# A change to a kernel

A Trainium2 kernel in Tile for eight cores. Each change is traced through the code before it is run; then its result is given, and at the end why.

## The inputs

From the reference program:

~~~python
kernel_name = 'mk_seq_preln_d1_jaxref_r8_99ad74'
_drawn_inputs = setup_float32
def setup_float32(seed: int=0):
    np.random.seed(seed)
    _w = jnp.asarray
    def _L0_attn_setup():
        import jax, jax.numpy as jnp
        import numpy as np
        import math
        HIDDEN = 512
        NUM_HEADS = 32
        HEAD_DIM = HIDDEN // NUM_HEADS
        SCALE = 1.0 / HEAD_DIM
        def _alibi_slopes(n_heads: int) -> np.ndarray:
            cp2 = 2 ** math.floor(math.log2(n_heads))
            base = 2 ** (-2 ** (-(math.log2(cp2) - 3)))
            slopes = base ** np.arange(1, cp2 + 1, dtype=np.float32)
            if cp2 != n_heads:
                extra_base = 2 ** (-2 ** (-(math.log2(2 * cp2) - 3)))
                n_rem = min(cp2, n_heads - cp2)
                extra = extra_base ** np.arange(1, 1 + 2 * n_rem, 2, dtype=np.float32)
                slopes = np.concatenate([slopes, extra])
            return slopes.astype(np.float32)
        key = jax.random.key(0)
        k1, k2, k3, k4, k5 = jax.random.split(key, 5)
        B, S = (2, 256)
        return {'hidden_states': jax.random.normal(k1, (B, S, HIDDEN), dtype=jnp.float32), 'w_attn': jax.random.normal(k2, (HIDDEN, 3 * HIDDEN), dtype=jnp.float32) * 0.02, 'b_attn': jnp.zeros((3 * HIDDEN,), dtype=jnp.float32), 'w_proj': jax.random.normal(k3, (HIDDEN, HIDDEN), dtype=jnp.float32) * 0.02, 'b_proj': jnp.zeros((HIDDEN,), dtype=jnp.float32)}
    _L0_attn_in = _L0_attn_setup()
    def _L0_ffn_setup():
        import jax, jax.numpy as jnp
        import numpy as np
        HIDDEN = 512
        INTER = 1376
        key = jax.random.key(0)
        k0, k1, k2, k3 = jax.random.split(key, 4)
        scale_h = 1.0 / np.sqrt(HIDDEN)
        scale_i = 1.0 / np.sqrt(INTER)
        return {'x': jax.random.normal(k0, (4, 32, HIDDEN), dtype=jnp.float32), 'w_gate': jax.random.normal(k1, (INTER, HIDDEN), dtype=jnp.float32) * scale_h, 'w_up': jax.random.normal(k2, (INTER, HIDDEN), dtype=jnp.float32) * scale_h, 'w_down': jax.random.normal(k3, (HIDDEN, INTER), dtype=jnp.float32) * scale_i}
    _L0_ffn_in = _L0_ffn_setup()
    _d = {'L0_attn_hidden_states': _L0_attn_in['hidden_states'], 'L0_attn_w_attn': _L0_attn_in['w_attn'], 'L0_attn_b_attn': _L0_attn_in['b_attn'], 'L0_attn_w_proj': _L0_attn_in['w_proj'], 'L0_attn_b_proj': _L0_attn_in['b_proj'], 'L0_ffn_w_gate': _L0_ffn_in['w_gate'], 'L0_ffn_w_up': _L0_ffn_in['w_up'], 'L0_ffn_w_down': _L0_ffn_in['w_down']}
    _x0 = _d['L0_attn_hidden_states']
    _d['L0_attn_hidden_states'] = jax.random.normal(jax.random.fold_in(jax.random.key(0), 1), (4, 512, 512), dtype=_x0.dtype)
    del _x0
    return _d
def setup_float32(seed=0):
    import zlib
    import numpy as np
    out = dict(_drawn_inputs(seed))
    spreads = {'L0_attn_b_attn': (0.0, 0.1), 'L0_attn_b_proj': (0.0, 0.1)}
    factors = {}
    for name, (base, spread) in spreads.items():
        noise = np.random.default_rng([zlib.crc32(name.encode()), seed]).standard_normal(out[name].shape)
        drawn = base * np.exp(spread * noise) if base else spread * noise
        out[name] = jnp.asarray(drawn.astype(out[name].dtype))
    for name, factor in factors.items():
        out[name] = (out[name] * factor).astype(out[name].dtype)
    return out
def setup_inputs():
    return {k: jnp.asarray(v).astype(jnp.bfloat16) for k, v in setup_float32(0).items()}
~~~

## The kernel

This version passes the check below.

~~~python
import numpy as np
import ml_dtypes
import concourse.bass as bass
import concourse.tile as tile
from concourse import mybir
from concourse.kernels.custom_comms.operand import get_peer_info
from concourse.libnrt import PhysicalAddress, logical_to_physical_core_id
F32 = mybir.dt.float32
BF16 = mybir.dt.bfloat16
ACT = mybir.ActivationFunctionType
ALU = mybir.AluOpType
PSUM = bass.MemoryType.PSUM
ENG = mybir.EngineType
S, H, NH, HD, P = 512, 512, 32, 16, 128
NL = 16
NIT = 11
VC = 17
LIMIT = 15.0
WIDE = 10
EPS = 1e-5
GROUP = [list(range(8))]
UNITS = (
    (("full", 0, 0), ("last", 0, 1), ("full", 1, 0)),
    (("full", 0, 0), ("full", 0, 1), ("full", 0, 2), ("last", 0, 3), ("full", 1, 2), ("full", 1, 0), ("full", 1, 1)),
)
def input_shard_spec():
    batch = ("core_a", "core_b")
    return {
        "L0_attn_hidden_states": (batch, None, None),
        "L0_ffn_w_gate": (None, batch),
        "L0_ffn_w_up": (None, batch),
        "L0_ffn_w_down": (batch, None),
    }
def _slopes():
    return ((2.0 ** (-0.25)) ** np.arange(1, NH + 1, dtype=np.float64)).reshape(2, 1, NL)
def _decay_table():
    sl = _slopes()
    p = np.arange(P).reshape(1, P, 1)
    lift = np.maximum(0.0, 127.0 * sl - 43.0)
    tab = np.zeros((2, P, 5, NL))
    tab[:, :, 0, :] = np.exp(sl * (p - 127) + lift)
    for d in range(1, 4):
        tab[:, :, d, :] = np.exp(-128.0 * d * sl)
    tab[:, :, 4, :] = sl
    return tab.astype(np.float32)
def _rel_table():
    q = np.arange(S).reshape(S, 1)
    k = np.arange(S).reshape(1, S)
    rel = np.where(k <= q, (k - q).astype(np.float64), -1e30)
    return rel.reshape(4, P, S).astype(np.float32)
def _code_tables():
    lam = 64.0
    p = np.arange(P)
    bits = np.stack([(p >> b) & 1 for b in range(7)]).astype(np.float64)
    kc = np.zeros((16, P))
    kc[0:7], kc[7:14], kc[14] = bits, 1.0 - bits, 1.0
    qc = lam * kc
    qc[14] = -7.0 * lam
    rows = np.arange(P)
    k_out = np.zeros((P, 2, 4, P))
    q_out = np.zeros((P, 2, 2, 4, P))
    for r in rows:
        k_out[r] = kc[r % 16]
        q_out[r, :, (r // 16) % 2, :, :] = qc[r % 16]
    return k_out.astype(ml_dtypes.bfloat16), q_out.astype(ml_dtypes.bfloat16)
def _head_blocks():
    m = np.zeros((P, 8), dtype=np.float32)
    for p in range(P):
        m[p, p // 16] = 1.0 / 16.0
    return m.astype(ml_dtypes.bfloat16)
def _head_masks():
    m = np.zeros((P, 2), dtype=np.float32)
    for p in range(P):
        m[p, (p // 16) % 2] = 1.0 / 16.0
    return m
def vidx(d, kt):
    return (0, 4, 7, 9)[d] + kt
def peer(arm, rank):
    dst = PhysicalAddress.from_phys(
        logical_to_physical_core_id(arm.logical - arm.logical % 8 + rank, 0), node_id=arm.pa.node_id
    )
    info = get_peer_info(arm.pa, dst)
    return {"pid": info.peer_pid, "routing_id": info.peer_routing_id, "dma_engine_mask": info.peer_dma_mask}
def lanes(arm, rank):
    return bin(peer(arm, rank)["dma_engine_mask"]).count("1")
def kernel(tc, ins, outs):
    nc = tc.nc
    out = outs[0]
    x = ins["L0_attn_hidden_states"]
    w_attn, b_attn = ins["L0_attn_w_attn"], ins["L0_attn_b_attn"]
    w_proj, b_proj = ins["L0_attn_w_proj"], ins["L0_attn_b_proj"]
    w_gate, w_up, w_down = ins["L0_ffn_w_gate"], ins["L0_ffn_w_up"], ins["L0_ffn_w_down"]
    ident_d = nc.inline_tensor(np.eye(P, dtype=np.float32).astype(ml_dtypes.bfloat16), name="identc")
    hm_d = nc.inline_tensor(_head_masks(), name="hmc")
    decay_d = nc.inline_tensor(_decay_table(), name="decayc")
    blk_d = nc.inline_tensor(_head_blocks(), name="blkc")
    rel_d = nc.inline_tensor(_rel_table(), name="relc")
    kcode, qcode = _code_tables()
    kcode_d = nc.inline_tensor(kcode, name="kcodec")
    qcode_d = nc.inline_tensor(qcode, name="qcodec")
    with (
        tc.tile_pool(name="const", bufs=1) as cp,
        tc.tile_pool(name="work", bufs=2) as wp,
        tc.tile_pool(name="prob", bufs=20) as pp,
        tc.tile_pool(name="psc", bufs=2, space=PSUM) as psc,
        tc.tile_pool(name="psa", bufs=2, space=PSUM) as psa,
        tc.tile_pool(name="psv", bufs=2, space=PSUM) as psv,
    ):
        xt = cp.tile([P, 4, H], BF16, name="xt")
        xv = x[0].rearrange("(t p) h -> t p h", p=P)
        for t in range(4):
            (nc.sync if t % 2 == 0 else nc.scalar).dma_start(out=xt[:, t, :], in_=xv[t])
        ident = cp.tile([P, P], BF16, name="ident")
        nc.scalar.dma_start(out=ident[:], in_=ident_d[:])
        par = nc.sync.snap(nc.sync.partition_id() % 2)
        wq = cp.tile([P, 4, 3, 2 * P], BF16, name="wq")
        wq_v = w_attn.rearrange("(k p) (j two c) -> two p k j c", p=P, j=3, two=2)
        wg_n = cp.tile([P, 6, P], BF16, name="wg_n")
        wu_n = cp.tile([P, 6, P], BF16, name="wu_n")
        wd_n = cp.tile([P, 768], BF16, name="wd_n")
        bvr = cp.tile([P, 3, 2 * P], BF16, name="bvr")
        nc.gpsimd.memset(bvr[:].bitcast(F32), 0.0)
        wtab = cp.tile([P, 5, NL], F32, name="wtab")
        for j in (1, 0):
            nc.sync.dma_start(out=wq[:, :, j, :], in_=wq_v[bass.ds(par, 1), :, :, j, :].squeeze(0))
        hm = cp.tile([P, 2], F32, name="hm")
        nc.scalar.dma_start(out=hm[:], in_=hm_d[:])
        nc.sync.dma_start(
            out=bvr[0:1], in_=b_attn.rearrange("(j two c) -> two j c", j=3, two=2)[bass.ds(par, 1)]
        )
        nc.sync.dma_start(out=wtab[:], in_=decay_d[bass.ds(par, 1)].squeeze(0))
        nc.sync.dma_start(out=wg_n[:], in_=w_gate[bass.ds(par * 608, 768), :].rearrange("(m p) h -> p m h", p=P))
        nc.sync.dma_start(out=wu_n[:], in_=w_up[bass.ds(par * 608, 768), :].rearrange("(m p) h -> p m h", p=P))
        nc.sync.dma_start(out=wq[:, :, 2, :], in_=wq_v[bass.ds(par, 1), :, :, 2, :].squeeze(0))
        nc.sync.dma_start(out=wd_n[:], in_=w_down[:, bass.ds(par * 608, 768)])
        xres = cp.tile([P, 2, H], BF16, name="xres")
        nc.sync.dma_start(
            out=xres[:], in_=x[0].rearrange("(c two p) h -> two p c h", two=2, p=P)[bass.ds(par, 1)].squeeze(0)
        )
        wpj = cp.tile([P, 4, H], BF16, name="wpj")
        nc.sync.dma_start(out=wpj[:], in_=w_proj.rearrange("(k p) h -> p k h", p=P))
        bpr = cp.tile([P, H], BF16, name="bpr")
        nc.vector.memset(bpr[:], 0.0)
        nc.sync.dma_start(out=bpr[0:1, :], in_=b_proj[:].unsqueeze(0))
        mhalf = cp.tile([P, 2], F32, name="mhalf")
        nc.vector.memset(mhalf[:], -0.5)
        km = cp.tile([P, 2, 4, S], BF16, name="km")
        warm = cp.tile([P, 512], BF16, name="warm")
        nc.vector.memset(warm[:], 0.0)
        nc.gpsimd.memset(km[:, 1].bitcast(F32), 0.0)
        scr = cp.tile([P, 2], F32, name="scr")
        nc.scalar.activation(out=scr[:], in_=mhalf[:], func=ACT.Exp)
        e0 = cp.tile([P, P], BF16, name="e0")
        nc.vector.memset(e0[:], 0.0)
        nc.vector.memset(e0[0:1, :], 1.0)
        ones = cp.tile([P, 256], BF16, name="ones")
        nc.vector.memset(ones[:], 1.0)
        nc.vector.memset(km[:, 0].bitcast(F32), 0.0)
        vp = cp.tile([P, 10, NL, VC], BF16, name="vp")
        blk = cp.tile([P, 8], BF16, name="blk")
        nc.sync.dma_start(out=blk[:], in_=blk_d[:])
        wall = cp.tile([P, 8, 1536], BF16, name="wall")
        wdn = cp.tile([P, 8, 768], BF16, name="wdn")
        xatt = [cp.tile([P, 2, 2, P], BF16, name=f"xatt{c}") for c in range(2)]
        yall = [cp.tile([P, 8, H], BF16, name="yall0")] + [cp.tile([P, 8, H // 2], BF16, name=f"yall1{h}") for h in range(2)]
        att = [cp.tile([P, 2, 2, P], BF16, name=f"att{c}") for c in range(2)]
        def stoke(n):
            wu = psa.tile([P, 512], F32, name="wu", tag="acc")
            for _ in range(n):
                nc.tensor.matmul(wu[:], lhsT=warm[:, 0:P], rhs=warm[:], start=True, stop=True)
        stoke(10)
        xnT = cp.tile([P, 4, S], BF16, name="xnT")
        xst = [cp.tile([P, 2, 6], F32, name=f"xst{u}") for u in range(2)]
        nc.vector.memset(xst[1][:], 0.0)
        xmv = [cp.tile([P, 2, 2], F32, name=f"xmv{u}") for u in range(2)]
        xrs = [cp.tile([P, 2], F32, name=f"xrs{u}") for u in range(2)]
        def stats_x(u):
            for t in range(2):
                nc.vector.bn_stats(out=xst[u][:, t, :], in_=xt[:, 2 * u + t, :])
            for t in range(2):
                nc.vector.bn_aggr(out=xmv[u][:, t, :], in_=xst[u][:, t, :])
            if u == 0:
                nc.vector.scalar_tensor_tensor(
                    out=xrs[u][:], in0=xmv[u][:, :, 1], scalar=EPS, in1=xst[1][:, :, 0], op0=ALU.add, op1=ALU.max
                )
            else:
                nc.vector.tensor_scalar_add(out=xrs[u][:], in0=xmv[u][:, :, 1], scalar1=EPS)
            nc.gpsimd.tensor_tensor(out=xrs[u][:], in0=xrs[u][:], in1=mhalf[:], op=ALU.pow)
        xn_of = {}
        def norm_x(tt):
            u, t = divmod(tt, 2)
            xn = wp.tile([P, H], BF16, name="xn", tag="xn")
            nc.vector.tensor_scalar(
                out=xn[:], in0=xt[:, tt, :], scalar1=xmv[u][:, t, 0:1], scalar2=xrs[u][:, t : t + 1], op0=ALU.subtract,
                op1=ALU.mult,
            )
            xn_of[tt] = xn
        def transpose_x(tt, pool, tag):
            xn = xn_of[tt]
            pt = pool.tile([P, 4, P], BF16, name="pt", tag=tag)
            for k in range(4):
                nc.tensor.transpose(pt[:, k, :], xn[:, k * P : (k + 1) * P], ident[:])
            (nc.vector.tensor_copy if tt == 0 else nc.scalar.copy)(out=xnT[:, :, tt * P : (tt + 1) * P], in_=pt[:])
        qm = cp.tile([P, 2, 2, S], BF16, name="qm")
        kT = cp.tile([P, 2, S], BF16, name="kT")
        peak = cp.tile([P, 2, 2, 2], F32, name="peak")
        def spread(i, put):
            for g in range(4):
                rows = slice(32 * g, 32 * g + 32)
                put(km[rows, i, g, :], rows, i)
        def qk_proj(u, i):
            pq = psv.tile([P, 256], F32, name="pq", tag="pv")
            pk = psa.tile([P, 256], F32, name="pk", tag="acc")
            toks = slice(256 * u, 256 * u + 256)
            for j, dst in ((0, pq), (1, pk)):
                nc.tensor.matmul(
                    dst[:], lhsT=bvr[:, j, i * P : (i + 1) * P], rhs=ones[:], start=True, stop=False
                )
                for k in range(4):
                    nc.tensor.matmul(
                        dst[:], lhsT=wq[:, k, j, i * P : (i + 1) * P], rhs=xnT[:, k, toks], start=False, stop=k == 3
                    )
            (nc.vector.tensor_copy if (u, i) == (0, 1) else nc.scalar.copy)(out=kT[:, i, toks], in_=pk[:])
            nc.vector.tensor_tensor(
                out=qm[:, i, :, toks],
                in0=pq[:].unsqueeze(1).to_broadcast([P, 2, 256]),
                in1=hm[:].unsqueeze(2).to_broadcast([P, 2, 256]),
                op=ALU.mult,
            )
            for j, src in ((0, pq), (1, pk)):
                nc.vector.tensor_reduce(
                    out=peak[:, u, j, i : i + 1], in_=src[:], axis=mybir.AxisListType.X, op=ALU.max,
                    apply_absolute_value=True,
                )
        def bound():
            top = cp.tile([P, 2], F32, name="top")
            prod = cp.tile([P, 2, 2], BF16, name="prod")
            okf = cp.tile([1, 33], F32, name="okf")
            oki = cp.tile([1, 1], mybir.dt.int32, name="oki")
            nc.vector.tensor_tensor(out=top[:], in0=peak[:, 0, 1, :], in1=peak[:, 1, 1, :], op=ALU.max)
            nc.vector.tensor_tensor(
                out=prod[:], in0=peak[:, :, 0, :], in1=top[:].unsqueeze(1).to_broadcast([P, 2, 2]), op=ALU.mult
            )
            pb = psa.tile([1, 32], F32, name="pb", tag="acc")
            for n in range(4):
                nc.tensor.matmul(
                    pb[:, 8 * n : 8 * n + 8], lhsT=prod[:, n // 2, n % 2 : n % 2 + 1], rhs=blk[:], start=True, stop=True
                )
            nc.vector.tensor_scalar(
                out=okf[:, 0:32], in0=pb[:], scalar1=LIMIT, scalar2=1.0, op0=ALU.is_le, op1=ALU.min, accum_out=okf[:, 32:33]
            )
            nc.vector.tensor_copy(out=oki[:], in_=okf[:, 32:33])
            return oki
        def v_proj(kt, pool, tag):
            pv = pool.tile([P, 2 * P], F32, name="pvp", tag=tag)
            for k in range(4):
                nc.tensor.matmul(
                    pv[:], lhsT=xnT[:, k, kt * P : (kt + 1) * P], rhs=wq[:, k, 2, :], start=k == 0, stop=False
                )
            nc.tensor.matmul(pv[:], lhsT=e0[:], rhs=bvr[:, 2, :], start=False, stop=True)
            nc.vector.tensor_tensor(
                out=vp[:, vidx(0, kt), :, 0:16],
                in0=pv[:].rearrange("p (h d) -> p h d", h=NL),
                in1=wtab[:, 0, :].unsqueeze(2).to_broadcast([P, NL, 16]),
                op=ALU.mult,
            )
        def v_scale(d, kt):
            nc.gpsimd.tensor_tensor(
                out=vp[:, vidx(d, kt), :, :],
                in0=vp[:, vidx(0, kt), :, :],
                in1=wtab[:, d, :].unsqueeze(2).to_broadcast([P, NL, VC]),
                op=ALU.mult,
            )
        mine = cp.tile([P, 1536], BF16, name="mine")
        mined = cp.tile([P, 768], BF16, name="mined")
        def weight_prep(j, pool, tag):
            src = (wg_n, wu_n, wd_n)[j]
            pt = pool.tile([P, 6, P], BF16, name="wt", tag=tag)
            for m in range(6):
                blk = src[:, m, :] if j < 2 else src[:, m * P : (m + 1) * P]
                nc.tensor.transpose(pt[:, m, :], blk, ident[:])
            return pt
        def weight_copy(j, pt):
            dst = mine[:, j * 768 : (j + 1) * 768] if j < 2 else mined[:]
            nc.vector.tensor_copy(out=dst, in_=pt[:].rearrange("p m q -> p (m q)"))
        def weight_send(cc, dst, src, sem, local):
            inc = cc.remote_dma_broadcast_einops(
                dst[:], src[:], remote_sem=sem, repeat="R p f -> S p R f", local_sem=local
            )
            cc.wait_inc(sem, inc, acquire=[dst[:]])
        def scores(c, kind, i, kt, gp, wide):
            sc = psc.tile([P, 2, 512], F32, name="sc", tag="sc")
            parts = [(i, 2 * c, 2, 0)] if kind == "full" else [(0, kt, 1, 0), (1, kt, 1, 256)]
            for ii, t, n, o in parts:
                for g in range(2):
                    rg = 2 * gp + g
                    cols = slice(kt * P, (kt + 1) * P)
                    rows = slice(0, P) if wide else slice(32 * rg, 32 * rg + 32)
                    nc.tensor.matmul(
                        sc[:, g, o : o + 256 * n],
                        lhsT=km[:, ii, rg, cols] if wide else kT[rows, ii, cols],
                        rhs=qm[rows, ii, :, t * P : (t + n) * P],
                        start=True,
                        stop=True,
                    )
            pt = pp.tile([P, 2, 2, 2, P], BF16, name="pt", tag="pt")
            nc.scalar.activation(out=pt[:].rearrange("p g t h q -> p (g t h q)"), in_=sc[:].rearrange("p g f -> p (g f)"), func=ACT.Exp)
            if kt >= 2 * c:
                dg = pt[:].rearrange("p g h t q -> p (g h) t q")[:, :, 0, :] if kind == "full" else pt[:].rearrange("p g i h q -> p (g i h) q")
                nc.gpsimd.affine_select(
                    out=dg, in_=dg, pattern=[[0, dg.shape[1]], [1, P]], compare_op=ALU.is_ge, fill=0.0, base=0,
                    channel_multiplier=-1,
                )
            return pt
        pvt = {}
        seen = {}
        def attend(c, kind, i, kt, gp, pt):
            total = (2 * c + 1) * 16 + 8
            parts = [(i, 2 * c, 0), (i, 2 * c + 1, 1)] if kind == "full" else [(0, kt, 0), (1, kt, 1)]
            for ii, t, s in parts:
                if (c, ii) not in pvt:
                    pvt[c, ii] = psv.tile([P, 2, 8, VC], F32, name="pv", tag="pv")
                    seen[c, ii] = 0
                for g in range(2):
                    for hh in range(2):
                        h = 2 * (2 * gp + g) + hh
                        n = seen[c, ii] = seen[c, ii] + 1
                        nc.tensor.matmul(
                            pvt[c, ii][:, t - 2 * c, h, :],
                            lhsT=pt[:, g, hh, s, :] if kind == "full" else pt[:, g, s, hh, :],
                            rhs=vp[:, vidx(t - kt, kt), 8 * ii + h, :],
                            start=n == 1,
                            stop=n == total,
                        )
                if seen[c, ii] == total:
                    normalize(c, ii, pvt[c, ii])
        def normalize(c, i, pv):
            rd = wp.tile([P, 2, 8], F32, name="rd", tag="rd")
            nc.vector.reciprocal(out=rd[:], in_=pv[:, :, :, 16])
            nc.vector.tensor_tensor(
                out=att[c][:, :, i, :].rearrange("p t (h d) -> p t h d", d=HD),
                in0=pv[:, :, :, 0:HD],
                in1=rd[:].unsqueeze(3).to_broadcast([P, 2, 8, HD]),
                op=ALU.mult,
            )
        def exchange(cc, c, parts, sem, local):
            n = 0
            for arm in tc.SwitchCoreId([ENG.Pool], n=128):
                r = arm.logical % 8
                pr = r % 2
                to = peer(arm, r ^ 1)
                n = 0
                for i in parts:
                    cc.remote_dma(xatt[c][:, pr, i, :], att[c][:, 1 - pr, i, :], remote_sem=sem, local_sem=local, **to)
                    n += lanes(arm, r ^ 1)
                for i in parts:
                    nc.gpsimd.tensor_copy(out=xatt[c][:, pr, i, :], in_=att[c][:, pr, i, :])
                cc.wait_inc(
                    local, n, acquire_for_writing=[att[c][:, 1 - pr, i, :] for i in parts], block_collective=True
                )
            cc.wait_inc(sem, n, acquire=[xatt[c][:, h, i, :] for h in range(2) for i in parts])
        def send_out(cc, piece, y, sem, rows, cols, queues):
            dst = yall[piece]
            src_v = dst[:].rearrange("p (b two) h -> two p b h", two=2)
            dst_v = out[:, rows, cols].rearrange("b (two p) h -> two p b h", two=2)
            def store():
                for two in range(2):
                    queues[two].dma_start(out=dst_v[two], in_=src_v[two])
            for arm in tc.SwitchCoreId([ENG.Pool] + ([ENG.SP] if piece == 0 else []), n=128):
                r = arm.logical % 8
                cc.remote_dma(dst[:, r, :], y[:], remote_sem=sem, **peer(arm, 0))
                if r == 0:
                    tot = 0
                    for s in range(8):
                        pa = PhysicalAddress.from_phys(
                            logical_to_physical_core_id(arm.logical + s, 0), node_id=arm.pa.node_id
                        )
                        tot += bin(get_peer_info(pa, arm.pa).peer_dma_mask).count("1")
                    cc.wait_inc(sem, tot, acquire=[dst[:]])
                    if piece == 0:
                        store()
                elif piece > 0:
                    nc.gpsimd.memset(dst[:].bitcast(F32), 0.0)
            if piece > 0:
                store()
        def post(cc, c, pp_, pg_, width):
            pool, tag = pp_
            po = pool.tile([P, 512], F32, name="po", tag=tag)
            nc.tensor.matmul(po[:], lhsT=ident[:], rhs=xres[:, c, :], start=True, stop=False)
            nc.tensor.matmul(po[:], lhsT=e0[:], rhs=bpr[:], start=False, stop=False)
            yield
            attnT = wp.tile([P, 4, P], BF16, name="attnT", tag="attnT")
            for i in range(2):
                pt = psa.tile([P, 2, P], BF16, name="ptp", tag="acc")
                for h in range(2):
                    nc.tensor.transpose(pt[:, h, :], xatt[c][:, h, i, :], ident[:])
                (nc.scalar.copy if c == 1 else nc.vector.tensor_copy)(out=attnT[:, 2 * i : 2 * i + 2, :], in_=pt[:])
                for h in range(2):
                    nc.tensor.matmul(
                        po[:], lhsT=attnT[:, 2 * i + h, :], rhs=wpj[:, 2 * h + i, :], start=False, stop=i + h == 2
                    )
                if i == 0:
                    yield
            st = wp.tile([P, 6], F32, name="st", tag="stb")
            mv = wp.tile([P, 2], F32, name="mv", tag="mvb")
            rs = wp.tile([P, 1], F32, name="rs", tag="rsb")
            xn = wp.tile([P, H], BF16, name="xn2", tag="xn2")
            x1 = wp.tile([P, H], F32, name="x1", tag="x1")
            nc.vector.bn_stats(out=st[:], in_=po[:])
            nc.vector.bn_aggr(out=mv[:], in_=st[:])
            nc.vector.tensor_scalar_add(out=rs[:], in0=mv[:, 1:2], scalar1=EPS)
            nc.gpsimd.tensor_tensor(out=rs[:], in0=rs[:], in1=mhalf[:, 0:1], op=ALU.pow)
            if c == 1:
                nc.scalar.copy(out=x1[:], in_=po[:])
            yield
            pt = psa.tile([P, 4, P], BF16, name="pt2", tag="acc")
            x2T = wp.tile([P, 4, P], BF16, name="x2T", tag="x2T")
            for hf in range(2):
                cols = slice(256 * hf, 256 * hf + 256)
                nc.vector.tensor_scalar(
                    out=xn[:, cols], in0=(x1 if c == 1 else po)[:, cols], scalar1=mv[:, 0:1], scalar2=rs[:, 0:1],
                    op0=ALU.subtract, op1=ALU.mult,
                )
                for k in (2 * hf, 2 * hf + 1):
                    nc.tensor.transpose(pt[:, k, :], xn[:, k * P : (k + 1) * P], ident[:])
                (nc.scalar.copy if c == 1 and hf == 1 else nc.vector.tensor_copy)(
                    out=x2T[:, 2 * hf : 2 * hf + 2, :], in_=pt[:, 2 * hf : 2 * hf + 2, :]
                )
            if c == 0:
                nc.vector.tensor_copy(out=x1[:], in_=po[:])
            yield
            pool, tag = pg_
            hT = wp.tile([P, NIT, P], BF16, name="hT", tag="hT")
            for b0 in range(0, NIT, width):
                nb = min(width, NIT - b0)
                pg = pool.tile([P, 2, width, P], F32, name="pg", tag=tag)
                for j in range(2):
                    for b in range(nb):
                        it = b0 + b
                        half, m = (0, it) if it < 5 else (1, it - 5)
                        for k in range(4):
                            o = j * 768 + m * P
                            nc.tensor.matmul(
                                pg[:, j, b, :],
                                lhsT=wall[:, 2 * k + half, o : o + P],
                                rhs=x2T[:, k, :],
                                start=k == 0,
                                stop=k == 3,
                            )
                    if j == 0:
                        yield
                th = wp.tile([P, 4, P], F32, name="th", tag="th")
                nc.scalar.activation(out=th[:, 0:nb, :], in_=pg[:, 0, 0:nb, :], func=ACT.Tanh, scale=0.5)
                nc.vector.scalar_tensor_tensor(
                    out=th[:, 0:nb, :], in0=th[:, 0:nb, :], scalar=1.0, in1=pg[:, 0, 0:nb, :], op0=ALU.add, op1=ALU.mult
                )
                nc.vector.tensor_tensor(out=hT[:, b0 : b0 + nb, :], in0=th[:, 0:nb, :], in1=pg[:, 1, 0:nb, :], op=ALU.mult)
                yield
            ncol = 1 if c == 0 else 2
            w = H // ncol
            for hcol in range(ncol):
                js = 4 // ncol
                pd = psa.tile([P, js, P], F32, name="pd", tag="acc")
                for it in range(NIT):
                    half, m = (0, it) if it < 5 else (1, it - 5)
                    nc.tensor.matmul(
                        pd[:],
                        lhsT=hT[:, it, :],
                        rhs=wdn[:].rearrange("p (j two) f -> p j two f", two=2)[
                            :, js * hcol : js * hcol + js, half, m * P : m * P + P
                        ],
                        start=it == 0,
                        stop=it == NIT - 1,
                    )
                    if it % 4 == 3 and c == 0:
                        yield
                y = wp.tile([P, w], BF16, name="y", tag=f"y{c}")
                nc.vector.scalar_tensor_tensor(
                    out=y[:], in0=pd[:].rearrange("p j q -> p (j q)"), scalar=0.5, in1=x1[:, hcol * w : hcol * w + w],
                    op0=ALU.mult, op1=ALU.add,
                )
                piece = c + hcol
                send_out(
                    cc, piece, y, cc.sems[5 + piece], slice(2 * c * P, (2 * c + 2) * P),
                    slice(hcol * w, hcol * w + w), [nc.sync, nc.scalar if piece == 2 else nc.sync],
                )
        def pump(gen, n):
            for _ in range(n):
                if next(gen, "end") == "end":
                    return
        todo = [(c, *un, gp) for c in range(2) for un in UNITS[c] for gp in range(2)]
        made = []
        done = [0]
        def produce(n):
            for _ in range(n):
                if len(made) < len(todo):
                    made.append(scores(*todo[len(made)], len(made) >= WIDE))
        def consume(n):
            for _ in range(n):
                attend(*todo[done[0]], made[done[0]])
                done[0] += 1
        def exact():
            vraw = cp.tile([P, 4, NL, HD], BF16, name="vraw")
            slow = cp.tile([P, 4, NL, VC], BF16, name="slow")
            rw = cp.tile([P, NL], F32, name="rw")
            rel = cp.tile([P, S], F32, name="rel")
            sb = cp.tile([P, S], F32, name="sb")
            pr = cp.tile([P, S], BF16, name="pr")
            prT = cp.tile([P, 4, P], BF16, name="prT")
            qs = cp.tile([P, 2, 2, P], BF16, name="qs")
            tiny = cp.tile([P, 4], F32, name="tiny")
            nc.vector.memset(slow[:], 1.0)
            for kt in range(4):
                nc.vector.reciprocal(out=rw[:], in_=vp[:, vidx(0, kt), :, 16])
                nc.vector.tensor_tensor(
                    out=vraw[:, kt], in0=vp[:, vidx(0, kt), :, 0:HD], in1=rw[:].unsqueeze(2).to_broadcast([P, NL, HD]),
                    op=ALU.mult,
                )
            with tc.For_i(0, 4) as t:
                nc.sync.dma_start(out=rel[:], in_=rel_d[bass.ds(t, 1)].squeeze(0))
                nc.vector.tensor_copy(out=qs[:], in_=qm[:].rearrange("p i h (t q) -> p i h t q", q=P)[:, :, :, bass.ds(t, 1), :].squeeze(3))
                for h in range(NL):
                    i, g, hh = h // 8, (h % 8) // 2, h % 2
                    rows = slice(32 * g, 32 * g + 32)
                    ps = psa.tile([P, S], F32, name="xs", tag="acc")
                    nc.tensor.matmul(
                        ps[:], lhsT=qs[rows, i, hh, :], rhs=kT[rows, i, :], start=True, stop=True
                    )
                    nc.vector.scalar_tensor_tensor(
                        out=sb[:], in0=rel[:], scalar=wtab[:, 4, h : h + 1], in1=ps[:], op0=ALU.mult, op1=ALU.add
                    )
                    nc.vector.tensor_reduce(
                        out=tiny[:, 0:1], in_=sb[:], axis=mybir.AxisListType.X, op=ALU.max, negate=True
                    )
                    nc.scalar.activation(
                        out=pr[:], in_=sb[:], func=ACT.Exp, bias=tiny[:, 0:1], accum_out=tiny[:, 1:2]
                    )
                    px = psv.tile([P, 4, P], BF16, name="px", tag="pv")
                    for kt in range(4):
                        nc.tensor.transpose(px[:, kt, :], pr[:, kt * P : (kt + 1) * P], ident[:])
                    nc.vector.tensor_copy(out=prT[:], in_=px[:])
                    po = psv.tile([P, HD], F32, name="xo", tag="pv")
                    for kt in range(4):
                        nc.tensor.matmul(
                            po[:], lhsT=prT[:, kt, :], rhs=vraw[:, kt, h, :], start=kt == 0, stop=kt == 3
                        )
                    nc.vector.reciprocal(out=tiny[:, 2:3], in_=tiny[:, 1:2])
                    nc.vector.tensor_scalar(
                        out=slow[:, bass.ds(t, 1), h, 0:HD].squeeze(1), in0=po[:], scalar1=tiny[:, 2:3], scalar2=None,
                        op0=ALU.mult,
                    )
            nc.sync.dma_start(out=kT[:].rearrange("p i (t k) -> p i t k", t=4), in_=kcode_d[:])
            nc.sync.dma_start(out=qm[:].rearrange("p i h (t q) -> p i h t q", q=P), in_=qcode_d[:])
            nc.vector.memset(vp[:, 4:10], 0.0)
            nc.vector.memset(wtab[:, 1:4, :], 0.0)
            nc.vector.tensor_copy(out=vp[:, 0:4], in_=slow[:])
            for t in range(2):
                for i in range(2):
                    nc.vector.tensor_copy(
                        out=att[0][:, t, i, :].rearrange("p (h d) -> p h d", d=HD), in_=slow[:, t, 8 * i : 8 * i + 8, 0:HD]
                    )
            for (c, kind, i, kt, gp), pt in list(zip(todo, made))[done[0] :]:
                nc.vector.memset(pt[:], 0.0)
                if kt >= 2 * c:
                    for s in range(1 if kind == "full" else 2):
                        for g in range(2):
                            nc.vector.tensor_copy(
                                out=pt[:, g, :, s, :] if kind == "full" else pt[:, g, s], in_=ident[:].unsqueeze(1).to_broadcast([P, 2, P])
                            )
        with tc.collective(
            replica_groups=GROUP,
            shared_outs=[wall[:], wdn[:], xatt[0][:], xatt[1][:]] + [t[:] for t in yall],
            sems=13,
        ) as cc:
            for u in range(2):
                stats_x(u)
                norm_x(2 * u)
                norm_x(2 * u + 1)
            nc.gpsimd.tensor_copy(
                out=vp[:, 0:4, :, 16], in_=wtab[:, 0, :].unsqueeze(1).to_broadcast([P, 4, NL])
            )
            for t in range(2):
                transpose_x(t, psc, "sc")
                stoke(1)
            qk_proj(0, 0)
            for t in range(2, 4):
                transpose_x(t, psc, "sc")
            produce(2)
            qk_proj(0, 1)
            produce(1)
            v_proj(0, psa, "acc")
            v_scale(1, 0)
            produce(1)
            v_proj(1, psa, "acc")
            produce(1)
            qk_proj(1, 0)
            produce(1)
            qk_proj(1, 1)
            produce(1)
            with tc.high_priority():
                oki = bound()
            consume(4)
            produce(1)
            consume(2)
            v_proj(2, psa, "acc")
            v_proj(3, psa, "acc")
            for d, kt in ((2, 0), (1, 1), (3, 0), (2, 1), (1, 2)):
                v_scale(d, kt)
            produce(1)
            wt = [weight_prep(j, psa, "acc") for j in range(2)]
            safe = nc.values_load(oki[0:1, 0:1], min_val=0, max_val=1)
            with tc.If(safe == 0):
                exact()
            exchange(cc, 0, [0, 1], cc.sems[2], cc.sems[10])
            for i in range(2):
                weight_copy(i, wt[i])
                spread(i, lambda dst, rows, i: nc.vector.tensor_copy(out=dst, in_=kT[rows, i, :]))
            with tc.high_priority():
                weight_send(cc, wall, mine, cc.sems[0], cc.sems[8])
            first = post(cc, 0, (psa, "acc"), (psa, "acc"), 2)
            last = post(cc, 1, (psv, "pv"), (psc, "sc"), 4)
            for n in (1, 0, 0, 2, 0, 0, 1, 1):
                produce(1)
                consume(1)
                pump(first, n)
                if n == 2:
                    weight_copy(2, weight_prep(2, psa, "acc"))
                    with tc.high_priority():
                        weight_send(cc, wdn, mined, cc.sems[1], cc.sems[9])
            exchange(cc, 1, [0], cc.sems[3], cc.sems[11])
            for n in (2, 2, 2, 2, 1, 0):
                produce(1)
                consume(1)
                pump(first, n)
            pump(last, 2)
            exchange(cc, 1, [1], cc.sems[4], cc.sems[12])
            for s, src in enumerate((mine, mined)):
                cc.wait_inc(
                    cc.sems[8 + s], nc.gpsimd.remote_dma_broadcast_local_sem_inc,
                    acquire_for_writing=[src[:]], block_collective=True,
                )
            nc.gpsimd.memset(wdn[0:32].rearrange("p (j two) f -> p j two f", two=2)[:, :, 1, 0:128], 0.0)
            pump(first, 3)
            pump(last, 1)
            pump(first, 3)
            pump(last, 1)
            pump(first, 1000)
            pump(last, 1000)
~~~

## The check

Each version is built for the chip and then run in the instruction-level simulator with its race detector on. The run must end, and the outputs must be finite and agree with the reference within bounds. A version can fail by a data race, a semaphore race, a deadlock, NaN or inf, wrong values, a read of memory that it has not written, or a refusal by the build. The simulator fills memory that was never written with NaN and refuses most reads of bytes that still belong to an earlier tile. Tile gives a tile its slot at its first write; tiles of one tag take their slots in the order in which the code first writes them, while other ready work may be reordered; a deadlock over slots is found when the kernel is built.

## Change 1, to the kernel above

~~~diff
--- before.py
+++ after.py
@@ -282,7 +282,7 @@
             return pt
         def weight_copy(j, pt):
             dst = mine[:, j * 768 : (j + 1) * 768] if j < 2 else mined[:]
-            nc.vector.tensor_copy(out=dst, in_=pt[:].rearrange("p m q -> p (m q)"))
+            (nc.scalar.copy if j == 0 else nc.vector.tensor_copy)(out=dst, in_=pt[:].rearrange("p m q -> p (m q)"))
         def weight_send(cc, dst, src, sem, local):
             inc = cc.remote_dma_broadcast_einops(
                 dst[:], src[:], remote_sem=sem, repeat="R p f -> S p R f", local_sem=local
@@ -391,7 +391,7 @@
             yield
             attnT = wp.tile([P, 4, P], BF16, name="attnT", tag="attnT")
             for i in range(2):
-                pt = psa.tile([P, 2, P], BF16, name="ptp", tag="acc")
+                pt = pool.tile([P, 2, P], BF16, name="ptp", tag=tag)
                 for h in range(2):
                     nc.tensor.transpose(pt[:, h, :], xatt[c][:, h, i, :], ident[:])
                 (nc.scalar.copy if c == 1 else nc.vector.tensor_copy)(out=attnT[:, 2 * i : 2 * i + 2, :], in_=pt[:])
@@ -413,7 +413,7 @@
             if c == 1:
                 nc.scalar.copy(out=x1[:], in_=po[:])
             yield
-            pt = psa.tile([P, 4, P], BF16, name="pt2", tag="acc")
+            pt = pool.tile([P, 4, P], BF16, name="pt2", tag=tag)
             x2T = wp.tile([P, 4, P], BF16, name="x2T", tag="x2T")
             for hf in range(2):
                 cols = slice(256 * hf, 256 * hf + 256)
@@ -509,6 +509,8 @@
             prT = cp.tile([P, 4, P], BF16, name="prT")
             qs = cp.tile([P, 2, 2, P], BF16, name="qs")
             tiny = cp.tile([P, 4], F32, name="tiny")
+            for kt in (2, 3):
+                v_proj(kt, psa, "acc")
             nc.vector.memset(slow[:], 1.0)
             for kt in range(4):
                 nc.vector.reciprocal(out=rw[:], in_=vp[:, vidx(0, kt), :, 16])
@@ -553,6 +555,16 @@
             nc.sync.dma_start(out=qm[:].rearrange("p i h (t q) -> p i h t q", q=P), in_=qcode_d[:])
             nc.vector.memset(vp[:, 4:10], 0.0)
             nc.vector.memset(wtab[:, 1:4, :], 0.0)
+            nc.vector.memset(wtab[:, 0, :], 1.0)
+            nc.vector.memset(bvr[:, 2, :], 0.0)
+            nc.vector.memset(xnT[:], 0.0)
+            nc.vector.memset(wq[:, :, 2, :], 0.0)
+            for k in range(2):
+                nc.vector.tensor_copy(out=xnT[:, k, (2 + k) * P : (3 + k) * P], in_=ident[:])
+                nc.vector.tensor_copy(
+                    out=wq[:, k, 2, :].rearrange("p (h d) -> p h d", d=HD), in_=slow[:, 2 + k, :, 0:HD]
+                )
+            nc.vector.memset(mined[:, 0:2], 0.0)
             nc.vector.tensor_copy(out=vp[:, 0:4], in_=slow[:])
             for t in range(2):
                 for i in range(2):
@@ -582,6 +594,7 @@
             for t in range(2):
                 transpose_x(t, psc, "sc")
                 stoke(1)
+            weight_copy(0, weight_prep(0, psa, "acc"))
             qk_proj(0, 0)
             for t in range(2, 4):
                 transpose_x(t, psc, "sc")
@@ -591,6 +604,8 @@
             v_proj(0, psa, "acc")
             v_scale(1, 0)
             produce(1)
+            weight_copy(1, weight_prep(1, psa, "acc"))
+            weight_send(cc, wall, mine, cc.sems[0], cc.sems[8])
             v_proj(1, psa, "acc")
             produce(1)
             qk_proj(1, 0)
@@ -602,37 +617,35 @@
             consume(4)
             produce(1)
             consume(2)
-            v_proj(2, psa, "acc")
-            v_proj(3, psa, "acc")
-            for d, kt in ((2, 0), (1, 1), (3, 0), (2, 1), (1, 2)):
+            for d, kt in ((2, 0), (1, 1), (3, 0), (2, 1)):
                 v_scale(d, kt)
             produce(1)
-            wt = [weight_prep(j, psa, "acc") for j in range(2)]
             safe = nc.values_load(oki[0:1, 0:1], min_val=0, max_val=1)
             with tc.If(safe == 0):
                 exact()
             exchange(cc, 0, [0, 1], cc.sems[2], cc.sems[10])
-            for i in range(2):
-                weight_copy(i, wt[i])
-                spread(i, lambda dst, rows, i: nc.vector.tensor_copy(out=dst, in_=kT[rows, i, :]))
+            spread(0, lambda dst, rows, i: nc.vector.tensor_copy(out=dst, in_=kT[rows, i, :]))
+            weight_copy(2, weight_prep(2, psa, "acc"))
             with tc.high_priority():
-                weight_send(cc, wall, mine, cc.sems[0], cc.sems[8])
+                weight_send(cc, wdn, mined, cc.sems[1], cc.sems[9])
+            spread(1, lambda dst, rows, i: nc.vector.tensor_copy(out=dst, in_=kT[rows, i, :]))
+            v_proj(2, psa, "acc")
+            v_scale(1, 2)
+            stoke(1)
             first = post(cc, 0, (psa, "acc"), (psa, "acc"), 2)
             last = post(cc, 1, (psv, "pv"), (psc, "sc"), 4)
             for n in (1, 0, 0, 2, 0, 0, 1, 1):
                 produce(1)
                 consume(1)
                 pump(first, n)
-                if n == 2:
-                    weight_copy(2, weight_prep(2, psa, "acc"))
-                    with tc.high_priority():
-                        weight_send(cc, wdn, mined, cc.sems[1], cc.sems[9])
+                if n == 1 and done[0] == 7:
+                    v_proj(3, psa, "acc")
             exchange(cc, 1, [0], cc.sems[3], cc.sems[11])
             for n in (2, 2, 2, 2, 1, 0):
                 produce(1)
                 consume(1)
                 pump(first, n)
-            pump(last, 2)
+            pump(last, 1)
             exchange(cc, 1, [1], cc.sems[4], cc.sems[12])
             for s, src in enumerate((mine, mined)):
                 cc.wait_inc(
@@ -640,7 +653,9 @@
                     acquire_for_writing=[src[:]], block_collective=True,
                 )
             nc.gpsimd.memset(wdn[0:32].rearrange("p (j two) f -> p j two f", two=2)[:, :, 1, 0:128], 0.0)
-            pump(first, 3)
+            pump(first, 1)
+            pump(last, 1)
+            pump(first, 2)
             pump(last, 1)
             pump(first, 3)
             pump(last, 1)
~~~

### Trace

1. The hunks in order.
 - `weight_copy`: j == 0 goes to `nc.scalar.copy`; PSUM `wt` to `mine`.
 - `post`: `ptp` and `pt2` move from `psa`/"acc" to `pool`/`tag`.
 - `exact`: adds `v_proj(2)`, `v_proj(3)`; later rewrites `wtab[:, 0]`, `bvr[:, 2]`, `xnT`, `wq[:, :, 2]`, `mined[:, 0:2]`.
 - Main body: weight preps 0 and 1 go early, and `weight_send` of `wall` goes before the If; `v_proj(2)`, `v_proj(3)` and `v_scale(1, 2)` go after it; `wdn` is prepared and sent right after the first exchange; `stoke(1)` is added; the `pump(last, ...)` calls are split.

2. Scalar copy. `wt` is bf16 [128,6,128], 1536 B in one bank. ScalarE may read PSUM at any dtype aligned to its element and write SBUF. The output `mine[:, 0:768]` has the same 768 elements. Legal.

3. Early prep 0. It reads `wg_n`, whose DMA is issued on the SP queue in the preamble, and `ident`. Could an ACT copy waiting for that DMA block something the DMA needs? For its data the DMA needs only `par` and DRAM, and no DMA ahead of it waits for that copy, so no cycle forms. Acc order is: stoke, stoke, `wt`0, `pk`(0,0). `wt`0 is freed by its copy, `pk` by its copy and reduction. Two slots suffice. Prep 1 lies between the `v_proj(0)` and `v_proj(1)` tiles and is freed by the vector copy into `mine[:, 768:1536]`. Both halves of `mine` are written before `weight_send` reads it.

4. The early send. `weight_send(cc, wall, mine, cc.sems[0], cc.sems[8])` sends, then `cc.wait_inc(sem, inc, acquire=[dst[:]])`. Could cores wait on each other in a ring? Each core's send reads only its own weights, and precedes its wait; no exchange result is needed, so likely all eight sends go out. `sems[0]` and `sems[8]` have this one use, plus the final `cc.sems[8 + s]` wait. `wall` has no local writer, and its readers in `post` follow the acquire in the code. `mine` has no writer after the send. A send pending over the If touches nothing in `exact`, which uses only `mined`. How the collective frame treats a loop inside the If is not printed, and no line shows a conflict.

5. Delayed values on the normal path. Column 16 of `vp[:, 0:4]` is written at the start. The six items consumed before the If are (0,0), (last 0,1), (1,0), two `gp` each, for c = 0: they read `vidx(0,0)`, `vidx(1,0)` = 4, `vidx(0,1)`. None reads kt 2 or 3. The four scales kept before the If read kt 0 and 1 only. After it, item 6 (kt 0, t 2 and 3) reads slots 7 and 9. Item 8 (kt 1) reads 5 and 8. Item 10 (kt 2) reads slot 2 and slot 6, made by `v_proj(2)` and `v_scale(1, 2)` before the loop. Item 12 (last, kt 3) reads slot 3.

6. Does `v_proj(3)` run, and once? The guard is `n == 1 and done[0] == 7`. Six were consumed earlier; the first trip has n = 1 and makes done 7, so it fires. Other trips with n = 1 have done 13 and 14. It fires once, before item 12.

7. Values on the exact path. `vraw` needs all four kt; `v_proj` for 2 and 3 inside `exact` writes their columns before the reciprocal and product. Afterwards the later `v_proj(2)` would overwrite `vp[:, 2]`: with what? `xnT[:, 0, 256:384]` is the identity, `wq[:, 0, 2]` is `slow[:, 2]`, the other k give zero there, the bias is zero and `wtab[:, 0]` is 1. The product is `slow[:, 2]`. For kt 3, `xnT[:, 1, 384:512]` meets `wq[:, 1, 2]` = `slow[:, 3]`. Values are bf16 through an fp32 sum of one term, so they return unchanged. Column 16 stays 1 from `slow`. `v_scale(1, 2)` multiplies by `wtab[:, 1]` = 0, agreeing with the zeroed slots 4 to 9. These rewrites follow the last reads of the real `xnT`, `wq` and bias: `qk_proj` is all done earlier. `wtab[:, 4]` is not altered and is used only in the loop above.

8. `mined[:, 0:2]` memset: the two elements are overwritten by `weight_copy(2)` after the If, which is a tracked write over write, so the send sees complete weights. It makes that copy wait for the If. Could `wt`2 then hold an acc slot that `exact` needs? Within a tag first writes follow code order, and the `exact` tiles `pvp` and `xs` come earlier, so `wt`2 cannot take a slot ahead of them. The two old `wt` tiles held over the If are gone.

9. Acc after the If: `wt`2, `pvp`(2), stoke, `po` of `first`, then `pvp`(3), `ptp`, `ptp`, `pt2`. `po` keeps one slot until its x1 copy; the others pass through the second, each freed by a copy that does not wait for a later acc tile. No cycle.

10. Tag "pv" for `last`. By `pump(last, 1)` all 6 + 8 + 6 = 20 items are consumed; `pvt[1,0]` and `pvt[1,1]` reach total 56 and are normalized. `po` takes one slot. `ptp` for i = 0 takes the other, is read by `scalar.copy` and freed; `ptp` for i = 1 follows; then `pt2`, with `po` freed by `bn_stats` and the `x1` copy since c = 1 normalizes from `x1`. `pool` is reassigned to `pg_` only after `pt2`. The two slots are separate banks, so a transpose's clearing of written-bits does not touch `po`'s sum. Within `pt2`, second-half transposes against the first-half copy are the same tile, which Tile orders by bank.

11. Pumps. `last` gets 1, then 1 (i = 0, reading `xatt[1][:, :, 0]` after exchange 1 part 0), 1 (i = 1, after part 1), 1 (`pt2`), then the rest. `first` still gets 14 before, then 1 + 2, 3, 1000. The `wdn` memset still precedes every down matmul: after 14, `first` is at group yields 10 of 12, and one more pump comes after the memset anyway.

12. `spread`: `km` halves 0 and 1 are still written before the first wide scores, index 10 (second trip); index 9 uses `kT`. Vector copies on matching 32-row blocks are legal.

13. Weighing: no fault certain or possible on the printed lines. The riskiest new access is the rewritten `vp[:, 2:4]` after `exact`, closed by the identity placed in `xnT` with `slow` in `wq`; next is the early `wall` send, closed by its own semaphores and by needing no exchange result. The forecast is a pass, the remaining doubt being the unprinted collective code around the If.

Verdict before the run: it passes the check (chance of passing: 83 in 100).

### Result

The version passed the check.

## Why change 1 passed

A near version deadlocked:

~~~text
concourse.bass_interp.DeadlockException: Deadlock detected!
Tile pvp_503 (needed by I-493, BassTileConditionalBlock from kernel.py::625) is waiting for a slot of tag 'acc' of pool 'psa' (bufs=2); only 1 of that tag's slots is held (by wt_472), but this control-flow block can't start until as many are free as its body uses.
If the tiles on a line above must be live at the same time, raise bufs= for their tag or give some of them another tag.
Core 0, ins I-849, BassTileSwitchBlock from kernel.py::348 deadlocked waiting for instruction I-842, InstTensorCopy from kernel.py::571 to complete in instruction I-849
[cut]
~~~

From that version to this one:

~~~diff
--- before.py
+++ after.py
@@ -621,5 +621,4 @@
                 v_scale(d, kt)
             produce(1)
-            wt2 = weight_prep(2, psa, "acc")
             safe = nc.values_load(oki[0:1, 0:1], min_val=0, max_val=1)
             with tc.If(safe == 0):
@@ -627,5 +626,5 @@
             exchange(cc, 0, [0, 1], cc.sems[2], cc.sems[10])
             spread(0, lambda dst, rows, i: nc.vector.tensor_copy(out=dst, in_=kT[rows, i, :]))
-            weight_copy(2, wt2)
+            weight_copy(2, weight_prep(2, psa, "acc"))
             with tc.high_priority():
                 weight_send(cc, wdn, mined, cc.sems[1], cc.sems[9])
~~~

The riskiest place is tag "acc" of `psa` (`bufs=2`) around `with tc.If(safe == 0)`. The message states the rule: the block cannot start until as many slots are free as its body uses. `exact` opens with two `v_proj(kt, psa, "acc")` tiles and goes on to `xs`, so it needs both.

The near version ran `wt2 = weight_prep(2, psa, "acc")` before the If and `weight_copy(2, wt2)` after it. That copy writes `mined`, and `exact` contains `nc.vector.memset(mined[:, 0:2], 0.0)`, so the copy must follow the block. The block needed the slot of `wt_472`; that slot waited for the copy; the copy waited for the block. This is the message's wait of `pvp_503`, a tile that the block I-493 needs, for a slot while `wt_472` holds one. The Switch block I-849 waiting for I-842 is a consequence, likely `exchange` waiting for the `att[0]` copies in `exact`.

Here `weight_copy(2, weight_prep(2, psa, "acc"))` stands after the If. Tiles of one tag are first written in code order, so `wt` cannot claim a slot before the `exact` tiles. The preps kept before the If, 0 and 1, are copied into `mine`, which `exact` never touches.

In the starting kernel `wt` 0 and 1 were also prepared before the If, but their copies wrote only `mine`, so nothing tied them to the block.

On a chip. No chip run of this version is shown, and a pass in the simulator leaves that open.

The trace in hindsight. The forecast was right, and step 8 decided it: it saw that the `mined` memset "makes that copy wait for the If" and that tag order keeps `wt`2 behind the `exact` tiles.

One statement in step 8 is false: "The two old `wt` tiles held over the If are gone." By the message's rule the block could not have started with both slots held, and that kernel passed. Their copies into `mine` had no dependence on `exact`, so they were released before it. Step 9's "each freed by a copy" is also not exact: the `stoke` tile has no reader and `pvp` is freed by the product in `v_proj`, but neither waits for a later acc tile, so its conclusion holds.

Step 4's open doubt about the collective frame around the If is settled as far as building and this run go. Whether the run took the `exact` branch is not shown, so step 7's values on that path rest on the code.

To carry over. When a tile is filled before a conditional block and copied after it, check whether that block writes the copy's destination and needs the same tag's slots. If it does both and needs more of those slots than the held tile leaves free, as `exact` does with `mined` and "acc", the prep can stand after the block, or its tile can have another tag, as the message suggests.
